# A change to a kernel

A Trainium2 kernel in raw Bass. Each change is traced through the code before it is run; then its result is given, and at the end why.

## The inputs

From the reference program:

~~~python
kernel_name = 'mk_adaln_ffn_d1_seqx_r4_8bed85'
~~~

The reference program's inputs, by name, type and shape:

~~~text
x: float32 [64, 64, 1024]
cond_128: float32 [64, 128]
fside_S_0: float32 [64]
L0_cond_weight: float32 [64, 16, 9]
L0_cond_c_weight: float32 [64, 128]
L0_ffn_gate: float32 [8, 16]
L0_ffn_kernel: float32 [1024, 1024]
L0_ffn_bias: float32 [1024]
L0_ffn_lora_A: float32 [16, 32, 1024]
L0_ffn_lora_B: float32 [16, 1024, 32]
L0_ffn_lora_A_shared: float32 [32, 1024]
L0_ffn_lora_B_shared: float32 [1024, 32]
~~~

## The kernel

This version passes the check below. Parts that the changes do not touch are left out, as marked.

~~~python
import numpy as np
import concourse.bass as bass
from concourse import mybir
from contextlib import ExitStack
F32 = mybir.dt.float32
F32R = mybir.dt.float32r
ALU = mybir.AluOpType
ACT = mybir.ActivationFunctionType
AX = mybir.AxisListType
P = 128
NS, C, L = 64, 64, 1024
D = 1024
G, CG, TAPS = 4, 16, 9
CD = 128
NL, R = 16, 32
NB = 8
SB = NS // NB
J = 8
CH, CL = 4, 4
MB = L // J + 1
HALO = TAPS // 2
KC = 8
R8, RQ = 8, R // 8
STACK = 3 * R
ROWS = STACK + 2
PAD = J - 1
WIN = 2 * J
XM = [0, 17, 33, 49, 66, 82, 98, 114, MB]
XC = len(XM) - 1
XH = 4
XSPLIT = XM[XH]
XLOAD = XSPLIT * J - HALO
# ... lines 33 to 45 stand in the diff
    ctx = ExitStack()
    with ctx:
        def sb(name, shape, dt=F32):
            return ctx.enter_context(nc.sbuf_tensor(name, shape, dt))
        def ps(name, shape):
            return ctx.enter_context(nc.psum_tensor(name, shape, F32))
        def sem(name):
            return ctx.enter_context(nc.semaphore(name))
        def early(*specs):
            with ExitStack() as own:
                return [own.enter_context(nc.sbuf_tensor(*s)) for s in specs]
        w_hi = sb("w_hi", [P, KC, D], F32R)
        w_raw, = early(("w_raw", [P, KC, D], F32))
        w_lo = sb("w_lo", [P, KC, D], F32R)
        y_hi0, y_lo0 = sb("y_hi0", [P, 2, KC, P], F32R), sb("y_lo0", [P, 2, KC, P], F32R)
        z_all, = early(("z_all", [C, WIN, CG, J], F32))
        as_st, bs_st, as_rep, bs_rep = early(("as_st", [P, KC, P], F32R), ("bs_st", [P, D], F32R),
                                             ("as_rep", [P, L], F32), ("bs_rep", [P, R, R], F32))
# ... lines 64 to 81 stand in the diff
            ("w_pad", [C, CG, PAD + TAPS + PAD], F32), ("cond_nat", [NS, CD], F32), ("cw_nat", [C, CD], F32),
            ("cond_t", [CD, NS], F32), ("cw_rep", [P, G, J, CG], F32), ("cbias", [1, C], F32),
            ("bias_rep", [1, G, J, CG], F32), ("ones", [1, NS], F32), ("gate_nat", [NB, NL], F32),
            ("gate_rep", [NB, NL, R8], F32), ("diag", [P, R8], F32))
# ... lines 86 to 93 stand in the diff
        spare = ps("spare", [P, 512])
        rank = ps("rank", [P, 512])
        ident_ready, halo_zero, pad_zero = sem("ident_ready"), sem("halo_zero"), sem("pad_zero")
        cw_in, cond_in, cbias_in, gate_in = sem("cw_in"), sem("cond_in"), sem("cbias_in"), sem("gate_in")
        as_in, bs_in, bias_in, bias_put = sem("as_in"), sem("bs_in"), sem("bias_in"), sem("bias_put")
        x_first = [sem(f"x_first{i}") for i in range(2)]
        kern_in = [sem(f"kern_in{ma}") for ma in range(4)]
        la_in, lb_in = [sem(f"la_in{q}") for q in range(RQ)], sem("lb_in")
        z_done, t_tr, thi_done, tlo_done = sem("z_done"), sem("t_tr"), sem("thi_done"), sem("tlo_done")
        cond_tr, cond_cp, cwrep_done, biasrep_done = sem("cond_tr"), sem("cond_cp"), sem("cwrep_done"), sem("biasrep_done")
        ctx_mm, ctx_done = sem("ctx_mm"), sem("ctx_done")
        gate_cp, gate_tr, diag_done, gmix_done = sem("gate_cp"), sem("gate_tr"), sem("diag_done"), sem("gmix_done")
        bs_turned, bs_hi, bs_lo = sem("bs_turned"), sem("bs_hi"), sem("bs_lo")
        as_hi, as_lo = sem("as_hi"), sem("as_lo")
        bias_split, ones_put = sem("bias_split"), sem("ones_put")
        w_mm, w_sum, whi_done, wlo_done = sem("w_mm"), sem("w_sum"), sem("whi_done"), sem("wlo_done")
# ... lines 110 to 116 stand in the diff
        ax_ready, ax_half, ax_summed = sem("ax_ready"), sem("ax_half"), sem("ax_summed")
        axhi_done, axlo_done = sem("axhi_done"), sem("axlo_done")
        tile_done, main_free = sem("tile_done"), sem("main_free")
        res_in = [sem(f"res_in{g}") for g in range(G)]
        stored = [sem(f"stored{g}") for g in range(G)]
# ... lines 122 to 142 stand in the diff
            at, end = ((0, XLOAD), (XLOAD, L))[half]
            for ch in chs:
                eng.dma_start(x_in[ch * 32:(ch + 1) * 32, :, HALO + at:HALO + end],
                              x_v[ch, 0:32, :, at:end]).then_inc(x_first[half], 16)
# ... lines 147 to 153 stand in the diff
        @block.sync
        def _(sp):
            sp.dma_start(cbias[:, :], cond_bias.rearrange("(a c) -> a c", a=1)).then_inc(cbias_in, 16)
# ... lines 157 to 183 left out
            def store(b, g):
                sp.wait_ge(main_free, b * G + (g + 1))
                put(b, g)
            def put(b, g):
                sp.dma_start(out_t[g, bass.ds(b * SB, SB)], res[:, g, :]).then_inc(stored[g], 16)
            sp.wait_ge(bs_hi, 1)
            sp.wait_ge(bs_lo, 1)
            load_res(0, 0)
# ... lines 192 to 198 stand in the diff
            for oh in range(2):
                for q, part in enumerate((be_hi, be_lo, be_hi)):
                    sp.dma_start(b_cur[q * R:(q + 1) * R, oh * 512:(oh + 1) * 512].bitcast(F32),
                                 part[oh * 64:oh * 64 + R, 0, :].bitcast(F32)).then_inc(b_first, 16)
            sp.wait_ge(be_hid, RQ)
            sp.wait_ge(be_lod, RQ)
# ... lines 205 to 245 left out
            for h in range(2):
                sp.wait_ge(main_free, NB * G + h)
                half = slice(h * 512, (h + 1) * 512)
# ... lines 249 to 252 left out
        def _(pool):
            nc.gpsimd.memset(ident[:, :], 0.0).then_inc(ident_ready, 1)
            pool.wait_ge(ident_ready, 1)
            nc.gpsimd.affine_select(out=ident[:, :], in_=ident[:, :], compare_op=ALU.not_equal, fill=1.0,
                                    base=0, pattern=[[-1, P]], channel_multiplier=1).then_inc(ident_ready, 1)
            nc.gpsimd.memset(ones[:, :], 1.0).then_inc(biasrep_done, 1)
            pool.wait_ge(cbias_in, 16)
            nc.gpsimd.tensor_copy(bias_rep[:, :, :, :], cbias[:, :].rearrange("a (g c) -> a g c", g=G)
# ... lines 261 to 286 stand in the diff
                                        ALU.subtract).then_inc(wlo_done, 1)
# ... lines 288 to 294 stand in the diff
                                    ALU.subtract).then_inc(bias_split, 1)
            pool.wait_ge(bias_split, 2)
            w_low(0)
            w_low(1)
# ... lines 299 to 307 stand in the diff
                pool.wait_ge(be_hid, b4 + 1)
                nc.gpsimd.tensor_tensor(be_lo[:, b4, :], be_raw[:, b4, :], be_hi[:, b4, :].bitcast(F32),
                                        ALU.subtract).then_inc(be_lod, 1)
# ... lines 311 to 324 stand in the diff
            x_low(2, 0, 1)
            unit(0, 1)
            with pool.Fori(1, NB - 1) as b:
                unit(b, 0)
                unit(b, 1)
            unit(NB - 1, 0, low=False)
        @block.scalar
        def _(act):
# ... lines 333 to 339 left out
            nc.scalar.activation(cond_t[:, :], rank[:, 0:NS], ACT.Copy).then_inc(cond_cp, 1)
            for w in range(2):
                act.wait_ge(t_tr, w + 1)
# ... lines 343 to 371 stand in the diff
            def a_high(b):
                nc.scalar.activation(a_part(0), a_row(b), ACT.Copy).then_inc(ahi_done, 1)
            def ax_high(u):
                act.wait_ge(ax_ready, u + 1)
                nc.scalar.activation(ax_sum[:, :], rank[R:2 * R, 0:2 * P], ACT.Copy).then_inc(ax_half, 1)
# ... lines 377 to 399 stand in the diff
                nc.scalar.activation(be_hi[:, b4, :], be_raw[:, b4, :], ACT.Copy).then_inc(be_hid, 1)
# ... lines 401 to 410 stand in the diff
                    ax_high(u)
# ... lines 412 to 425 stand in the diff
            unit(0, 1, rank_first=False)
            with act.Fori(1, NB - 1) as b:
                unit(b, 0)
                unit(b, 1)
            unit(NB - 1, 0, low=False)
            unit(NB - 1, 1, y=False, low=False)
        @block.vector
        def _(dve):
            nc.vector.memset(w_pad[:, :, 0:PAD], 0.0).then_inc(pad_zero, 1)
# ... lines 435 to 440 stand in the diff
            dve.wait_ge(cw_in, 16)
            wide = PAD + TAPS + PAD
            nc.vector.tensor_copy(z_all[:, :, :, :], bass.AP(w_pad[:, :, :].tensor, 0, [[CG * wide, C], [1, WIN], [wide, CG], [1, J]])
                                  ).then_inc(z_done, 1)
            dve.wait_ge(cond_cp, 1)
            nc.vector.tensor_copy(cw_rep[:, :, :, :], rank[:, NS:NS + C].rearrange("p (g c) -> p g c", g=G)
# ... lines 447 to 452 stand in the diff
                                        part.bitcast(F32), ALU.subtract).then_inc(tlo_done, 1)
            def x_turn(b, c):
                m0, m1 = XM[c], XM[c + 1]
                blocks = x_in[:, :, :].rearrange("p c (m j) -> p m c j", j=J)[:, m0:m1]
                nc.vector.transpose(x_tr[:, m0:m1, :, :].rearrange("p m n g -> p m (n g)"), blocks).then_inc(xt_done, 1)
            def x_turns(b, c0, c1):
# ... lines 459 to 466 stand in the diff
                u = b * 2 + h
                t, mh = order[i]
                dve.wait_ge(conv_ready, u * CT + (i + 1))
                if not (first and i < 2):
                    dve.wait_ge(y_turned, u * CT + (i - 1))
                term = ctx_all[:, 2 * h + t, bass.ds(b * SB, SB)].unsqueeze(1).broadcast_to([P, 64, SB])
                nc.vector.tensor_tensor(y_add[:, i % 2, :].rearrange("p (m n) -> p m n", n=SB),
                                        conv[i % 2][:, :].rearrange("p (m n) -> p m n", n=SB),
                                        term, ALU.add).then_inc(conv_free, 1)
                if first and i >= 2:
                    dve.wait_ge(y0_lo, i - 1)
                elif not first and isinstance(u, int) and u == 1 and i < 2:
                    dve.wait_ge(y0_lo, i + 3)
                elif not first:
                    dve.wait_ge(ylo_done, u * CT + (i - 1 - CT))
# ... lines 482 to 487 stand in the diff
                nc.vector.tensor_tensor(y_part(y_lo, 0, t, mh), y_stage[:, i % 2, :],
# ... lines 489 to 495 stand in the diff
                dve.wait_ge(kern_in[k // 2], 64)
                dve.wait_ge(w_mm, m + 1)
                nc.vector.tensor_tensor(w_raw[:, k, half], w_bank(m), w_raw[:, k, half], ALU.add).then_inc(w_sum, 1)
            def a_turn(q):
                dve.wait_ge(a_mm, q + 1)
                nc.vector.transpose(a_eff[:, :, :, q * R8:(q + 1) * R8].rearrange("p (h b) k r -> p h k b r", h=2),
                                    a_out(q)).then_inc(a_done, 1)
            def b_turn(s):
                dve.wait_ge(b_mm, s + 1)
# ... lines 505 to 511 stand in the diff
            t_low(0)
            t_low(1)
            x_first_low(0)
            dve.wait_ge(ctx_mm, 1)
            nc.vector.tensor_copy(ctx_all[:, :, :], rank[:, 256:512].rearrange("p (g n) -> p g n", g=G)).then_inc(ctx_done, 1)
            dve.wait_ge(bs_in, 48)
            nc.vector.transpose(bs_t[0:STACK, :].rearrange("r (p o) -> r o p", p=R), bs_rep[0:STACK, :, :]).then_inc(bs_turned, 1)
            dve.wait_ge(diag_done, 1)
            dve.wait_ge(gate_tr, 1)
            nc.vector.tensor_tensor(gmix[:, :, :], diag[:, :].unsqueeze(1).broadcast_to([P, NB, R8]),
                                    spare[:, 0:NB].unsqueeze(2).broadcast_to([P, NB, R8]), ALU.mult).then_inc(gmix_done, 1)
# ... lines 523 to 528 stand in the diff
            y_first_low(1)
            dve.wait_ge(x_first[1], 64)
# ... lines 531 to 543 left out
            y_tile(0, 0, 2, FIRST, first=True)
            y_first_low(2)
            w_add(6)
            w_add(7)
            y_tile(0, 0, 3, FIRST, first=True)
# ... lines 549 to 554 stand in the diff
            w_add(11)
            b_turn(2)
            b_turn(3)
            nc.vector.memset(x_in[:, :, 0:HALO], 0.0).then_inc(halo_zero, 1)
            nc.vector.memset(x_in[:, :, HALO + L:], 0.0).then_inc(halo_zero, 1)
# ... lines 560 to 564 left out
            def ax_steps(u):
                dve.wait_ge(ax_half, u + 1)
                nc.vector.tensor_tensor(ax_sum[:, :], rank[0:R, 0:2 * P], ax_sum[:, :], ALU.add).then_inc(ax_summed, 1)
                dve.wait_ge(axhi_done, u * 2 + 2)
                nc.vector.tensor_tensor(ax_st[2 * R:STACK, :], ax_sum[:, :],
                                        ax_st[0:R, :].bitcast(F32), ALU.subtract).then_inc(axlo_done, 1)
            def finish(b, g):
# ... lines 572 to 593 stand in the diff
            y_tile(0, 1, 3)
# ... lines 595 to 601 stand in the diff
            unit(NB - 1, 0, turn=False)
            unit(NB - 1, 1, y=False)
            dve.wait_ge(res_in[G - 1], NB * 16)
            for h in range(2):
                half = slice(h * 512, (h + 1) * 512)
                dve.wait_ge(tile_done, NB * G + h)
                nc.vector.tensor_tensor(res[:, G - 1, half], main[1][:, half], res[:, G - 1, half],
                                        ALU.add).then_inc(main_free, 1)
        @block.tensor
        def _(pe):
            mm = nc.tensor.matmul
# ... lines 613 to 617 left out
            for w in range(2):
                for s in range(J):
                    last = nc.tensor.transpose(main[0][:, (w * J + s) * C:(w * J + s + 1) * C],
# ... lines 621 to 626 left out
            for g in range(G):
                cols = rank[:, 256 + g * NS:256 + (g + 1) * NS]
                mm(cols, cw_rep[:, g, :, :].rearrange("p j c -> p (j c)"), cond_t[:, :], start=True, stop=False)
                last = mm(cols, bias_rep[:, g, :, :].rearrange("a j c -> a (j c)"), ones[:, :], start=False, stop=True)
            last.then_inc(ctx_mm, 1)
            def convolve(b, h, i, order=ORDER, first=False):
                u = b * 2 + h
                t, mh = order[i]
                if first:
                    pe.wait_ge(x0_hi, 2 * mh + (t + 1))
                else:
                    pe.wait_ge(xlo_done, u * 2 + (t + 1))
                if not (first and i < 2):
                    pe.wait_ge(conv_free, u * CT + (i - 1))
                n = 0
                for lhs, rhs in ((t_hi, x_hi), (t_hi, x_lo), (t_lo, x_hi)):
                    if first and rhs is x_lo:
                        pe.wait_ge((x0_lo, x0_pool)[t], mh + 1)
# ... lines 645 to 659 stand in the diff
                else:
                    pe.wait_ge(w_sum, m - 1)
                mm(w_bank(m), as_st[0:STACK, m // 2, :], bs_st[0:STACK, (m % 2) * 512:(m % 2 + 1) * 512],
                   start=True, stop=True).then_inc(w_mm, 1)
            def mix_a(q):
                pe.wait_ge(la_in[q], 16)
                if q < 2:
                    pe.wait_ge(gmix_done, 1)
# ... lines 668 to 678 stand in the diff
                    pe.wait_ge(conv_free, CT)
                    pe.wait_ge(lb_in, 16)
                else:
                    pe.wait_ge(b_turned, s - 1)
                for oh in range(2):
                    last = mm(conv[s % 2][oh * 64:(oh + 1) * 64, :], gmix[:, :, :].rearrange("p b r -> p (b r)"),
# ... lines 685 to 692 left out
            def lowrank(t, halves=(0, 1)):
                for n in halves:
                    last = mm(main[t][:, n * 512:(n + 1) * 512], ax_st[0:ROWS, t * P:(t + 1) * P],
                              b_half(n), start=False, stop=True)
                last.then_inc(tile_done, 1)
            def with_a(h):
                for k in range(KC):
                    lhs = a_cur[:, k, :, :].rearrange("p a r -> p (a r)")
                    for y in (y_hi, y_lo):
                        last = mm(rank[0:2 * R, 0:2 * P], lhs, y[h][:, :, k, :],
# ... lines 703 to 720 left out
            def chunk(k, tiles=(0, 1)):
                if 0 in tiles:
                    pe.wait_ge(y0_lo, 2 if k < 4 else 4)
# ... lines 724 to 729 stand in the diff
            convolve(0, 0, 2, FIRST, first=True)
            merge(6)
            merge(7)
            chunk(1)
            convolve(0, 0, 3, FIRST, first=True)
# ... lines 735 to 767 left out
            def unit(b, h, y=True, final=False, late=False):
                u = b * 2 + h
                nb, nh = (b, 1) if h == 0 else (b + 1, 0)
                pe.wait_ge(ylo_done, u * CT - 2)
                pe.wait_ge(main_free, u * 2 - 1)
                for k in range(4):
                    dense(h, 0, k)
                pe.wait_ge(ylo_done, u * CT)
                pe.wait_ge(acur_done, b + 1)
# ... lines 777 to 793 stand in the diff
                        for k in range(KC):
                            dense(h, 1, k, (n,))
                        lowrank(1, (n,))
                    return
# ... lines 798 to 809 stand in the diff
            with pe.Fori(1, NB - 1) as b:
                unit(b, 0)
                unit(b, 1)
            unit(NB - 1, 0)
            unit(NB - 1, 1, y=False, final=True)
# ... lines 815 to 829 left out
~~~

## The check

Each version is built for the chip and then run in the instruction-level simulator with its race detector on. The run must end, and the outputs must be finite and agree with the reference within bounds. A version can fail by a data race, a semaphore race, a deadlock, NaN or inf, wrong values, a read of memory that it has not written, or a refusal by the build. The simulator fills memory that was never written with NaN and refuses most reads of bytes that still belong to an earlier tile. The race detector takes semaphore waits and drains, with what follows from them, as order. Queue order serves between TensorE's matmuls and transposes, except in the row-tile case below; on another engine it does not order a compute instruction's write after an earlier compute instruction's read, whatever the distance. It also counts as data races, when nothing orders them, two engines on one PSUM bank and 32-partition quadrant, reads included; two matmuls from different row tiles of one tiling mode into one bank and quadrant; and two Pool instructions in which different Q7 cores both read or both write the same 16 partitions, the cores being counted from each operand's start partition. A wait on an engine's compute instruction covers its earlier compute instructions. Most reads of SBUF or PSUM bytes last written under another tensor's name are refused, padding included.

## Change 1, to the kernel above

~~~diff
--- before.py
+++ after.py
@@ -33,13 +33,16 @@
 FIRST = ((0, 0), (1, 0), (0, 1), (1, 1))
 ORDER = ((0, 0), (0, 1), (1, 0), (1, 1))
 CT = 4
+NP = MB // 2
+FT = 6
+SUM, EVEN, ODD = range(3)
 def adaln_ffn(nc, x, cond, cond_bias, conv_w, cond_w, gate, kern, bias,
               lora_a, lora_b, lora_as, lora_bs, out):
     b_scratch = nc.dram_tensor("b_scratch", [2, NB, R, D], F32, kind="Internal").ap()
     x_v = x.rearrange("n (g ch cl) l -> ch (n g) cl l", g=G, ch=CH)
     x_t = x.rearrange("n (g co) l -> g n co l", g=G)
     out_t = out.rearrange("n (g co) l -> g n co l", g=G)
-    kern_v = kern.rearrange("(ma mm jh jl) d -> ma jh mm (jl d)", ma=4, mm=32, jh=4)
+    kern_v = kern.rearrange("(i m e h l) d -> i e h m (l d)", i=2, m=32, e=2, h=4)
     la_v = lora_a.rearrange("n (r q) l -> (n r) q l", q=RQ)
     lb_v = lora_b.rearrange("n (o8 ol) r -> (n o8) (ol r)", o8=R8)
     bias_v = bias.rearrange("(o8 oh ol) -> oh o8 ol", o8=R8, oh=2)
@@ -64,18 +67,20 @@
         y_hi1, y_lo1 = sb("y_hi1", [P, 2, KC, P], F32R), sb("y_lo1", [P, 2, KC, P], F32R)
         bs_t, bias_nat, bias_hi, bias_lo = early(("bs_t", [P, D], F32), ("bias_nat", [16, 64], F32),
                                                  ("bias_hi", [16, 64], F32R), ("bias_lo", [16, 64], F32R))
+        _, t01_raw = early(("res_front3", [P, 2, D], F32), ("t01_raw", [P, G, J, CG], F32))
         _, be_raw = early(("res_front", [P, 2, D], F32), ("be_raw", [P, RQ, 512], F32))
         _, be_lo = early(("res_front2", [P, 2, D], F32), ("be_lo", [P, RQ, 512], F32R))
         res = sb("res", [P, G, D])
         la, = early(("la", [P, RQ, L], F32))
-        be_hi = sb("be_hi", [P, RQ, 512], F32R)
+        be_hi, = early(("be_hi", [P, RQ, 512], F32R))
+        xd_hi, xd_lo = sb("xd_hi", [P, 2, NP, SB], F32R), sb("xd_lo", [P, 2, NP, SB], F32R)
         ax_st, ax_sum = sb("ax_st", [P, 2 * P], F32R), sb("ax_sum", [R, 2 * P])
         a_cur = sb("a_cur", [P, KC, 2, R], F32R)
-        sb("front_rest", [P, D])
+        t01_hi, t01_lo = sb("t01_hi", [P, G, J, CG], F32R), sb("t01_lo", [P, G, J, CG], F32R)
         lb, = early(("lb", [P, 2, 2048], F32))
         x_in = sb("x_in", [P, CL, L + 2 * HALO])
-        x_tr = sb("x_tr", [P, MB, SB, G])
-        x_hi, x_lo = sb("x_hi", [P, 2, MB, SB], F32R), sb("x_lo", [P, 2, MB, SB], F32R)
+        x_tr = sb("x_tr", [P, MB + 1, SB, G])
+        x_hi, x_lo = sb("x_hi", [P, 2, 2, NP + 1, SB], F32R), sb("x_lo", [P, 2, 2, NP + 1, SB], F32R)
         t_hi, t_lo = sb("t_hi", [P, G, WIN, CG], F32R), sb("t_lo", [P, G, WIN, CG], F32R)
         y_add, y_stage = sb("y_add", [P, 2, 512]), sb("y_stage", [P, 2, 512])
         (w_pad, cond_nat, cw_nat, cond_t, cw_rep, cbias, bias_rep, ones, gate_nat, gate_rep, diag) = early(
@@ -86,8 +91,8 @@
         a_eff = sb("a_eff", [P, NB, KC, R])
         b_cur = sb("b_cur", [P, D], F32R)
         ctx_all = sb("ctx_all", [P, G, NS])
-        ident = sb("ident", [P, P])
-        gmix = sb("gmix", [P, NB, R8])
+        ident, gmix = early(("ident", [P, P], F32), ("gmix", [P, NB, R8], F32))
+        xd = sb("xd", [P, NP, SB])
         y_hi, y_lo = (y_hi0, y_hi1), (y_lo0, y_lo1)
         main = [ps(f"main{i}", [P, D]) for i in range(2)]
         conv = [ps(f"conv{i}", [P, 512]) for i in range(2)]
@@ -110,7 +115,8 @@
         a_mm, a_done, b_mm, b_turned = sem("a_mm"), sem("a_done"), sem("b_mm"), sem("b_turned")
         be_hid, be_lod, be_out, b_first = sem("be_hid"), sem("be_lod"), sem("be_out"), sem("b_first")
         x0_hi, x0_lo, x0_pool, y0_lo = sem("x0_hi"), sem("x0_lo"), sem("x0_pool"), sem("y0_lo")
-        x_loaded, xt_done, xhi_done, xlo_done = sem("x_loaded"), sem("xt_done"), sem("xhi_done"), sem("xlo_done")
+        t01_copied, t01_sum, t01_split = sem("t01_copied"), sem("t01_sum"), sem("t01_split")
+        x_loaded, xt_done, xd_done, xhi_done, xlo_done = sem("x_loaded"), sem("xt_done"), sem("xd_done"), sem("xhi_done"), sem("xlo_done")
         conv_ready, conv_free = sem("conv_ready"), sem("conv_free")
         y_turned, yhi_done, ylo_done = sem("y_turned"), sem("yhi_done"), sem("ylo_done")
         ahi_done, acur_done, b_loaded = sem("ahi_done"), sem("acur_done"), sem("b_loaded")
@@ -122,21 +128,33 @@
         block = ctx.enter_context(nc.Block())
         def y_part(y, h, t, mh):
             return y[h][:, t, 4 * mh:4 * mh + 4, :].rearrange("p k s -> p (k s)")
+        def y_parity(y, h, t, e):
+            return y[h][:, t].rearrange("p (i e l) s -> p e i (l s)", i=2, e=2)[:, e]
+        def y_staged(e):
+            return y_stage[:, e, :].rearrange("p (i f) -> p i f", i=2)
+        def x_raw(g, i0=0, i1=NP + 1):
+            return x_tr[:, 2 * i0:2 * i1, :, g].rearrange("p (i e) n -> p e i n", e=2)
+        def x_block(e, i0, g):
+            return x_tr[:, 2 * i0 + e:2 * i0 + e + 2 * NP - 1:2, :, g]
+        def x_half(half):
+            return ((0, XSPLIT // 2), (XSPLIT // 2, NP + 1))[half]
         def x_part(t, half):
-            m0, m1 = ((0, XSPLIT), (XSPLIT, MB))[half]
-            return t[:, m0:m1, :]
+            i0, i1 = x_half(half)
+            return t[:, :, i0:i1, :]
         def a_row(b):
             return a_eff[:, bass.ds(b, 1), :, :].rearrange("p a k (q r) -> p (a k) q r", q=RQ)
         def a_part(i):
             return a_cur[:, :, i, :].rearrange("p k (r q) -> p k q r", q=RQ)
         def b_half(n):
             return b_cur[0:ROWS, :].rearrange("p (oh o8 ol) -> p o8 oh ol", oh=2, o8=R8)[:, 4 * n:4 * n + 4]
-        def ordered(t, jl):
-            return t.rearrange("p (q l) (h m) -> p q l h m", l=2, h=4)[:, :, jl]
-        def natural(t, jl):
-            return t.rearrange("p (q m h l) -> p q h m l", m=32, h=4, l=2)[:, :, :, :, jl]
+        def ordered(t, i, jl):
+            return t.rearrange("p (i e l) (h m) -> p i e l h m", i=2, e=2, h=4)[:, i, :, jl]
+        def natural(t, i, jl):
+            return t.rearrange("p (i m e h l) -> p i e h m l", i=2, m=32, e=2, h=4)[:, i, :, :, :, jl]
         def w_bank(m):
             return (spare, rank)[m % 2][:, :]
+        def f_bank(part):
+            return (conv[0], conv[1], spare)[part][:, :]
         def a_out(q):
             return main[1][:, (q % 2) * 512:(q % 2 + 1) * 512].rearrange("p (b k m) -> p b k m", b=2, m=32)
         def load_first(eng, half, chs):
@@ -147,7 +165,7 @@
         def load_w(eng, ma):
             for jh in range(4):
                 eng.dma_start(w_raw[jh * 32:(jh + 1) * 32, 2 * ma:2 * ma + 2, :].rearrange("m j d -> m (j d)"),
-                              kern_v[ma, jh]).then_inc(kern_in[ma], 16)
+                              kern_v[ma // 2, ma % 2, jh]).then_inc(kern_in[ma], 16)
         def load_shared(eng, q):
             eng.dma_start(as_rep[q * R:(q + 1) * R, :], lora_as).then_inc(as_in, 16)
             eng.dma_start(bs_rep[q * R:(q + 1) * R, :, :], lora_bs.rearrange("(p o) r -> p o r", p=R)).then_inc(bs_in, 16)
@@ -192,7 +210,7 @@
             sp.wait_ge(bias_put, 32)
             load_res(0, 1)
             sp.wait_ge(b_mm, RQ)
-            sp.wait_ge(halo_zero, 4)
+            sp.wait_ge(halo_zero, 5)
             load_x(1)
             sp.wait_ge(be_hid, 1)
             sp.wait_ge(be_lod, 1)
@@ -261,26 +279,38 @@
                                   .unsqueeze(2).broadcast_to([1, G, J, CG])).then_inc(biasrep_done, 1)
             def x_first_low(half):
                 pool.wait_ge(x0_hi, 2 * half + 2)
-                nc.gpsimd.tensor_tensor(x_part(x_lo[:, 1], half), x_part(x_tr[:, :, :, 1], half),
+                nc.gpsimd.tensor_tensor(x_part(x_lo[:, 1], half), x_raw(1, *x_half(half)),
                                         x_part(x_hi[:, 1], half).bitcast(F32), ALU.subtract).then_inc(x0_pool, 1)
             x_first_low(0)
             pool.wait_ge(x0_pool, 1)
-            for jl in range(2):
-                pool.wait_ge(as_hi, jl + 1)
-                nc.gpsimd.tensor_tensor(ordered(as_st[2 * R:STACK], jl), natural(as_rep[2 * R:STACK, :], jl),
-                                        ordered(as_st[2 * R:STACK], jl).bitcast(F32), ALU.subtract).then_inc(as_lo, 1)
+            for n in range(4):
+                i, jl = n // 2, n % 2
+                pool.wait_ge(as_hi, n + 1)
+                nc.gpsimd.tensor_tensor(ordered(as_st[2 * R:STACK], i, jl), natural(as_rep[2 * R:STACK, :], i, jl),
+                                        ordered(as_st[2 * R:STACK], i, jl).bitcast(F32), ALU.subtract).then_inc(as_lo, 1)
             pool.wait_ge(bs_hi, 1)
             nc.gpsimd.tensor_tensor(bs_st[R:2 * R, :], bs_t[R:2 * R, :], bs_st[R:2 * R, :].bitcast(F32),
                                     ALU.subtract).then_inc(bs_lo, 1)
-            def x_low(u, h, t, count=1):
-                pool.wait_ge(xhi_done, u * 2 + (t + 1))
-                nc.gpsimd.tensor_tensor(x_lo[:, t], x_tr[:, :, :, 2 * h + t], x_hi[:, t].bitcast(F32),
-                                        ALU.subtract).then_inc(xlo_done, count)
-            def y_low(u, h, i, order=ORDER):
-                t, mh = order[i]
+            def x_low_second(t):
+                pool.wait_ge(xhi_done, t + 1)
+                nc.gpsimd.tensor_tensor(x_lo[:, t], x_raw(2 + t), x_hi[:, t].bitcast(F32),
+                                        ALU.subtract).then_inc(xlo_done, 1)
+            def x_low(u, h, t):
+                pool.wait_ge(xhi_done, u * 4 + (2 * t - 5))
+                nc.gpsimd.tensor_tensor(xd_lo[:, t], xd[:, :, :], xd_hi[:, t].bitcast(F32), ALU.subtract).then_inc(xlo_done, 1)
+                pool.wait_ge(xhi_done, u * 4 + (2 * t - 4))
+                nc.gpsimd.tensor_tensor(x_lo[:, t, :, 0:NP], x_raw(2 * h + t, 0, NP), x_hi[:, t, :, 0:NP].bitcast(F32),
+                                        ALU.subtract).then_inc(xlo_done, 1)
+            def y_low_second(i):
+                t, mh = ORDER[i]
+                pool.wait_ge(yhi_done, CT + i + 1)
+                nc.gpsimd.tensor_tensor(y_part(y_lo, 1, t, mh), y_stage[:, i % 2, :],
+                                        y_part(y_hi, 1, t, mh).bitcast(F32), ALU.subtract).then_inc(ylo_done, 1)
+            def y_low(u, h, i):
+                t, e = i // 2, i % 2
                 pool.wait_ge(yhi_done, u * CT + (i + 1))
-                nc.gpsimd.tensor_tensor(y_part(y_lo, h, t, mh), y_stage[:, i % 2, :],
-                                        y_part(y_hi, h, t, mh).bitcast(F32), ALU.subtract).then_inc(ylo_done, 1)
+                nc.gpsimd.tensor_tensor(y_parity(y_lo, h, t, e), y_staged(e),
+                                        y_parity(y_hi, h, t, e).bitcast(F32), ALU.subtract).then_inc(ylo_done, 1)
             def w_low(k):
                 pool.wait_ge(whi_done, k + 1)
                 nc.gpsimd.tensor_tensor(w_lo[:, k, :], w_raw[:, k, :], w_hi[:, k, :].bitcast(F32),
@@ -288,7 +318,7 @@
             def a_low(b):
                 pool.wait_ge(ahi_done, b + 1)
                 nc.gpsimd.tensor_tensor(a_part(1), a_row(b), a_part(0).bitcast(F32), ALU.subtract).then_inc(acur_done, 1)
-            pool.wait_ge(as_lo, 2)
+            pool.wait_ge(as_lo, 4)
             pool.wait_ge(bs_lo, 1)
             pool.wait_ge(bias_split, 1)
             nc.gpsimd.tensor_tensor(bias_lo[:, :], bias_nat[:, :], bias_hi[:, :].bitcast(F32),
@@ -299,9 +329,9 @@
             x_first_low(1)
             w_low(2)
             w_low(3)
-            x_low(1, 1, 0, count=3)
+            x_low_second(0)
             w_low(4)
-            x_low(1, 1, 1)
+            x_low_second(1)
             a_low(0)
             w_low(5)
             for b4 in range(RQ):
@@ -311,14 +341,15 @@
             w_low(6)
             w_low(7)
             for i in range(CT):
-                y_low(1, 1, i)
+                y_low_second(i)
             def unit(b, h, y=True, low=True):
                 u = b * 2 + h
                 if y:
-                    for i in range(CT):
-                        y_low(u + 1, 1 - h, i)
-                        if low and i >= 2:
-                            x_low(u + 2, h, i - 2)
+                    for t in range(2):
+                        y_low(u + 1, 1 - h, 2 * t)
+                        y_low(u + 1, 1 - h, 2 * t + 1)
+                        if low:
+                            x_low(u + 2, h, t)
                 if low and h == 1:
                     a_low(b + 1)
             x_low(2, 0, 0)
@@ -343,29 +374,44 @@
                 nc.scalar.activation(t_hi[:, :, w * J:(w + 1) * J, :].rearrange("p g s c -> p s g c"),
                                      main[0][:, w * 512:(w + 1) * 512].rearrange("p (s g c) -> p s g c", s=J, g=G),
                                      ACT.Copy).then_inc(thi_done, 1)
+            nc.scalar.activation(t01_raw[:, :, :, :].rearrange("p g s c -> p s g c"),
+                                 main[0][:, 512:1024].rearrange("p (s g c) -> p s g c", s=J, g=G), ACT.Copy).then_inc(t01_copied, 1)
             act.wait_ge(gate_in, 16)
             nc.scalar.activation(gate_rep[:, :, :], gate_nat[:, :].unsqueeze(2).broadcast_to([NB, NL, R8]),
                                  ACT.Copy).then_inc(gate_cp, 1)
             def x_first_high(half):
                 act.wait_ge(xt_done, (half + 1) * XH)
                 for t in range(2):
-                    nc.scalar.activation(x_part(x_hi[:, t], half), x_part(x_tr[:, :, :, t], half), ACT.Copy).then_inc(x0_hi, 1)
+                    nc.scalar.activation(x_part(x_hi[:, t], half), x_raw(t, *x_half(half)), ACT.Copy).then_inc(x0_hi, 1)
             x_first_high(0)
             act.wait_ge(as_in, 48)
-            for jl in range(2):
-                nc.scalar.activation(ordered(as_st[0:STACK], jl), natural(as_rep[0:STACK, :], jl),
+            for n in range(4):
+                i, jl = n // 2, n % 2
+                nc.scalar.activation(ordered(as_st[0:STACK], i, jl), natural(as_rep[0:STACK, :], i, jl),
                                      ACT.Copy).then_inc(as_hi, 1)
             act.wait_ge(bs_turned, 1)
             nc.scalar.activation(bs_st[0:STACK, :], bs_t[0:STACK, :], ACT.Copy).then_inc(bs_hi, 1)
             act.wait_ge(bias_in, 32)
             nc.scalar.activation(bias_hi[:, :], bias_nat[:, :], ACT.Copy).then_inc(bias_split, 1)
-            def y_high(u, h, i, order=ORDER):
+            def y_high_first(u, i, order):
                 t, mh = order[i]
+                act.wait_ge(y_turned, u * CT + i + 1)
+                nc.scalar.activation(y_part(y_hi, u, t, mh), y_stage[:, i % 2, :], ACT.Copy).then_inc(yhi_done, 1)
+            def y_high(u, h, i):
+                t, e = i // 2, i % 2
                 act.wait_ge(y_turned, u * CT + (i + 1))
-                nc.scalar.activation(y_part(y_hi, h, t, mh), y_stage[:, i % 2, :], ACT.Copy).then_inc(yhi_done, 1)
+                nc.scalar.activation(y_parity(y_hi, h, t, e), y_staged(e), ACT.Copy).then_inc(yhi_done, 1)
             def x_high(u, h, t):
-                act.wait_ge(conv_ready, u * CT + (2 * t + 2 - CT))
-                nc.scalar.activation(x_hi[:, t], x_tr[:, :, :, 2 * h + t], ACT.Copy).then_inc(xhi_done, 1)
+                if isinstance(u, int) and u == 2:
+                    act.wait_ge(conv_ready, 2 * CT)
+                    act.wait_ge(b_first, 96)
+                    act.wait_ge(be_out, 128)
+                else:
+                    act.wait_ge(conv_ready, u * FT + (3 * t - 7))
+                act.wait_ge(xd_done, u * 4 + (2 * t - 7))
+                nc.scalar.activation(xd_hi[:, t], xd[:, :, :], ACT.Copy).then_inc(xhi_done, 1)
+                act.wait_ge(xd_done, u * 4 + (2 * t - 6))
+                nc.scalar.activation(x_hi[:, t, :, 0:NP], x_raw(2 * h + t, 0, NP), ACT.Copy).then_inc(xhi_done, 1)
             def w_high(k):
                 act.wait_ge(w_sum, 2 * k + 2)
                 nc.scalar.activation(w_hi[:, k, :], w_raw[:, k, :], ACT.Copy).then_inc(whi_done, 1)
@@ -377,23 +423,26 @@
                 act.wait_ge(ax_summed, u + 1)
                 for q in range(2):
                     nc.scalar.activation(ax_st[q * R:(q + 1) * R, :], ax_sum[:, :], ACT.Copy).then_inc(axhi_done, 1)
-            def x_high_first(t, count):
+            def x_high_second(t):
                 act.wait_ge(conv_ready, t + 3)
-                nc.scalar.activation(x_hi[:, t], x_tr[:, :, :, 2 + t], ACT.Copy).then_inc(xhi_done, count)
-            y_high(0, 0, 0, FIRST)
-            y_high(0, 0, 1, FIRST)
+                nc.scalar.activation(x_hi[:, t], x_raw(2 + t), ACT.Copy).then_inc(xhi_done, 1)
+            y_high_first(0, 0, FIRST)
+            y_high_first(0, 1, FIRST)
             w_high(0)
             w_high(1)
             x_first_high(1)
             w_high(2)
             act.wait_ge(a_done, RQ)
             a_high(0)
-            y_high(0, 0, 2, FIRST)
+            act.wait_ge(a_mm, RQ)
+            act.wait_ge(t01_sum, 1)
+            nc.scalar.activation(t01_hi[:, :, :, :], t01_raw[:, :, :, :], ACT.Copy).then_inc(t01_split, 1)
+            y_high_first(0, 2, FIRST)
             w_high(3)
-            x_high_first(0, 3)
-            y_high(0, 0, 3, FIRST)
+            x_high_second(0)
+            y_high_first(0, 3, FIRST)
             w_high(4)
-            x_high_first(1, 1)
+            x_high_second(1)
             w_high(5)
             act.wait_ge(b_turned, RQ)
             for b4 in range(RQ):
@@ -401,10 +450,10 @@
             w_high(6)
             w_high(7)
             act.wait_ge(w_mm, 2 * KC)
-            y_high(1, 1, 0)
-            y_high(1, 1, 1)
+            y_high_first(1, 0, ORDER)
+            y_high_first(1, 1, ORDER)
             ax_high(0)
-            y_high(1, 1, 2)
+            y_high_first(1, 2, ORDER)
             def unit(b, h, y=True, low=True, rank_first=True):
                 u = b * 2 + h
                 if rank_first:
@@ -412,14 +461,12 @@
                 if low and h == 1:
                     a_high(b + 1)
                 if y:
-                    for i in range(CT):
-                        y_high(u + 1, 1 - h, i)
-                        if low and i >= 2:
-                            if h == 0 and i == 2:
-                                act.wait_ge(xt_done, b * XC + 2 * XC)
-                            x_high(u + 2, h, i - 2)
-            y_high(1, 1, 3)
-            act.wait_ge(xt_done, 2 * XC)
+                    for t in range(2):
+                        y_high(u + 1, 1 - h, 2 * t)
+                        y_high(u + 1, 1 - h, 2 * t + 1)
+                        if low:
+                            x_high(u + 2, h, t)
+            y_high_first(1, 3, ORDER)
             x_high(2, 0, 0)
             ax_high(1)
             x_high(2, 0, 1)
@@ -435,6 +482,7 @@
             nc.vector.memset(w_pad[:, :, PAD + TAPS:], 0.0).then_inc(pad_zero, 1)
             nc.vector.memset(x_in[:, :, 0:HALO], 0.0).then_inc(halo_zero, 1)
             nc.vector.memset(x_in[:, :, HALO + L:], 0.0).then_inc(halo_zero, 1)
+            nc.vector.memset(x_tr[:, MB:, :, :], 0.0).then_inc(halo_zero, 1)
             dve.wait_ge(ident_ready, 2)
             nc.vector.tensor_reduce(diag[:, :], ident[:, :].rearrange("p (n r) -> p r n", r=R8), AX.X, ALU.add).then_inc(diag_done, 1)
             dve.wait_ge(pad_zero, 2)
@@ -447,6 +495,8 @@
                                   .unsqueeze(2).broadcast_to([P, G, J, CG])).then_inc(cwrep_done, 1)
             def t_low(w):
                 dve.wait_ge(thi_done, w + 1)
+                if w == 1:
+                    dve.wait_ge(t01_copied, 1)
                 part = t_hi[:, :, w * J:(w + 1) * J, :].rearrange("p g s c -> p s g c")
                 nc.vector.tensor_tensor(t_lo[:, :, w * J:(w + 1) * J, :].rearrange("p g s c -> p s g c"),
                                         main[0][:, w * 512:(w + 1) * 512].rearrange("p (s g c) -> p s g c", s=J, g=G),
@@ -459,8 +509,8 @@
                 if c0 == 0:
                     dve.wait_ge(x_loaded, b * 64)
                     if isinstance(b, int) and b == 1:
-                        dve.wait_ge(halo_zero, 4)
-                    dve.wait_ge(xlo_done, b * 4)
+                        dve.wait_ge(halo_zero, 5)
+                    dve.wait_ge(xlo_done, b * 8 - 6)
                 for c in range(c0, c1):
                     x_turn(b, c)
             def y_tile(b, h, i, order=ORDER, first=False):
@@ -482,6 +532,30 @@
                 dve.wait_ge(conv_free, u * CT + (i + 1))
                 nc.vector.transpose(y_stage[:, i % 2, :].rearrange("p (a l n c) -> p a n l c", a=2, l=2, n=SB),
                                     y_add[:, i % 2, :].rearrange("p (a m n) -> p a n m", a=2, n=SB)).then_inc(y_turned, 1)
+            def x_diff(u, b, h, t):
+                g = 2 * h + t
+                dve.wait_ge(xt_done, b * XC + XC)
+                dve.wait_ge(xlo_done, u * 4 + (2 * t - 7))
+                nc.vector.tensor_tensor(xd[:, :, :], x_block(0, 1, g), x_block(1, 0, g), ALU.subtract).then_inc(xd_done, 1)
+                dve.wait_ge(xd_done, u * 4 + (2 * t - 7))
+                nc.vector.tensor_tensor(x_block(0, 0, g), x_block(0, 0, g), x_block(1, 0, g), ALU.subtract).then_inc(xd_done, 1)
+            def y_pair(b, h, t):
+                u = b * 2 + h
+                at = 3 * t - 4
+                term = ctx_all[:, 2 * h + t, bass.ds(b * SB, SB)].unsqueeze(1).broadcast_to([P, NP, SB])
+                dve.wait_ge(conv_ready, u * FT + (at + 1))
+                dve.wait_ge(y_turned, u * CT + 2 * t)
+                nc.vector.tensor_tensor(y_add[:, 1, :].rearrange("p (m n) -> p m n", n=SB),
+                                        f_bank(SUM).rearrange("p (m n) -> p m n", n=SB), term, ALU.add).then_inc(conv_free, 1)
+                for e, part in enumerate((EVEN, ODD)):
+                    dve.wait_ge(conv_ready, u * FT + (at + 2 + e))
+                    dve.wait_ge(conv_free, u * FT + (at + 1 + e))
+                    nc.vector.tensor_tensor(y_add[:, e, :], f_bank(part), y_add[:, 1, :], ALU.add).then_inc(conv_free, 1)
+                for e in range(2):
+                    dve.wait_ge(conv_free, u * FT + (at + 2 + e))
+                    dve.wait_ge(ylo_done, u * CT + (2 * t + e - 5))
+                    nc.vector.transpose(y_stage[:, e, :].rearrange("p (a l n c) -> p a n l c", a=2, l=2, n=SB),
+                                        y_add[:, e, :].rearrange("p (a m n) -> p a n m", a=2, n=SB)).then_inc(y_turned, 1)
             def y_first_low(i):
                 t, mh = FIRST[i]
                 dve.wait_ge(yhi_done, i + 1)
@@ -489,7 +563,7 @@
                                         y_part(y_hi, 0, t, mh).bitcast(F32), ALU.subtract).then_inc(y0_lo, 1)
             def x_first_low(half):
                 dve.wait_ge(x0_hi, 2 * half + 1)
-                nc.vector.tensor_tensor(x_part(x_lo[:, 0], half), x_part(x_tr[:, :, :, 0], half),
+                nc.vector.tensor_tensor(x_part(x_lo[:, 0], half), x_raw(0, *x_half(half)),
                                         x_part(x_hi[:, 0], half).bitcast(F32), ALU.subtract).then_inc(x0_lo, 1)
             def w_add(m):
                 k, half = m // 2, slice((m % 2) * 512, (m % 2 + 1) * 512)
@@ -505,7 +579,7 @@
                 nc.vector.transpose(
                     be_raw[:, :, :].rearrange("p b (o i) -> p i b o", o=R8)[:, s * 16:(s + 1) * 16],
                     conv[s % 2][:, :].rearrange("p (i r) -> p i r", r=R)).then_inc(b_turned, 1)
-            dve.wait_ge(halo_zero, 2)
+            dve.wait_ge(halo_zero, 3)
             dve.wait_ge(x_first[0], 64)
             for c in range(XH):
                 x_turn(0, c)
@@ -523,6 +597,9 @@
             dve.wait_ge(ctx_done, 1)
             y_tile(0, 0, 0, FIRST, first=True)
             y_tile(0, 0, 1, FIRST, first=True)
+            nc.vector.tensor_tensor(t01_raw[:, :, :, :].rearrange("p g s c -> p s g c"),
+                                    main[0][:, 0:512].rearrange("p (s g c) -> p s g c", s=J, g=G),
+                                    t01_raw[:, :, :, :].rearrange("p g s c -> p s g c"), ALU.add).then_inc(t01_sum, 1)
             w_add(0)
             w_add(1)
             y_first_low(0)
@@ -549,6 +626,10 @@
             w_add(8)
             w_add(9)
             y_first_low(3)
+            dve.wait_ge(t01_split, 1)
+            nc.vector.tensor_tensor(t01_lo[:, :, :, :], t01_raw[:, :, :, :], t01_hi[:, :, :, :].bitcast(F32),
+                                    ALU.subtract).then_inc(t01_split, 1)
+            dve.wait_ge(t01_split, 2)
             b_turn(0)
             b_turn(1)
             w_add(10)
@@ -572,22 +653,23 @@
                 dve.wait_ge(tile_done, b * G + (g + 1))
                 dve.wait_ge(res_in[g], b * 16 + 16)
                 nc.vector.tensor_tensor(res[:, g, :], main[g % 2][:, :], res[:, g, :], ALU.add).then_inc(main_free, 1)
-            def unit(b, h, y=True, turn=True):
+            def unit(b, h, y=True, turn=True, begun=False):
                 u = b * 2 + h
-                ax_steps(u)
                 nb, nh = (b, 1) if h == 0 else (b + 1, 0)
+                if not begun:
+                    ax_steps(u)
                 if y:
-                    y_tile(nb, nh, 0)
+                    y_pair(nb, nh, 0)
                 if turn and h == 0:
-                    x_turns(b + 1, 0, 4)
+                    x_turns(b + 1, 0, XC)
+                finish(b, 2 * h)
+                if turn:
+                    x_diff(u + 2, b + 1, h, 0)
                 if y:
-                    y_tile(nb, nh, 1)
-                if turn and h == 0:
-                    x_turns(b + 1, 4, XC)
-                finish(b, 2 * h)
+                    y_pair(nb, nh, 1)
+                if turn:
+                    x_diff(u + 2, b + 1, h, 1)
                 if y:
-                    y_tile(nb, nh, 2)
-                    y_tile(nb, nh, 3)
                     finish(b, 2 * h + 1)
             ax_steps(0)
             y_tile(0, 1, 2)
@@ -595,7 +677,10 @@
             finish(0, 0)
             finish(0, 1)
             x_turns(1, 0, XC)
-            unit(0, 1)
+            x_diff(2, 1, 0, 0)
+            ax_steps(1)
+            x_diff(2, 1, 0, 1)
+            unit(0, 1, begun=True)
             with dve.Fori(1, NB - 1) as b:
                 unit(b, 0)
                 unit(b, 1)
@@ -645,15 +730,37 @@
                     if first and lhs is t_lo:
                         pe.wait_ge(tlo_done, 2)
                     for w in range(2):
-                        rows = slice(mh * 64 + w, mh * 64 + w + 64)
                         at = J - J * w
-                        last = mm(conv[i % 2][:, :], lhs[:, 2 * h + t, at:at + J, :].rearrange("p s c -> p (s c)"),
-                                  rhs[:, t, rows, :].rearrange("p m n -> p (m n)"), start=n == 0, stop=n == 5)
-                        n += 1
+                        for e in range(2):
+                            i0 = mh * 32 + (e + w) // 2
+                            last = mm(conv[i % 2][:, e * 256:(e + 1) * 256],
+                                      lhs[:, 2 * h + t, at:at + J, :].rearrange("p s c -> p (s c)"),
+                                      rhs[:, t, (e + w) % 2, i0:i0 + 32, :].rearrange("p m n -> p (m n)"),
+                                      start=n == 0, stop=n == 11)
+                            n += 1
                 last.then_inc(conv_ready, 1)
+            def fast(b, h, t):
+                u = b * 2 + h
+                g = 2 * h + t
+                taps = [(tt[:, g, at:at + J, :].rearrange("p s c -> p (s c)"), tl[:, g, at:at + J, :].rearrange("p s c -> p (s c)"))
+                        for tt, tl, at in ((t01_hi, t01_lo, 0), (t_hi, t_lo, J), (t_hi, t_lo, 0))]
+                blocks = [tuple(v.rearrange("p m n -> p (m n)") for v in pair)
+                          for pair in ((x_hi[:, t, 1, 0:NP, :], x_lo[:, t, 1, 0:NP, :]),
+                                       (x_hi[:, t, 0, 0:NP, :], x_lo[:, t, 0, 0:NP, :]), (xd_hi[:, t], xd_lo[:, t]))]
+                pe.wait_ge(xlo_done, u * 4 + (2 * t - 4))
+                if isinstance(u, int) and u == 2 and t == 0:
+                    pe.wait_ge(conv_free, 2 * CT)
+                    pe.wait_ge(t01_split, 2)
+                for part in (SUM, EVEN, ODD):
+                    if not (isinstance(u, int) and u == 2 and t == 0):
+                        pe.wait_ge(conv_free, u * FT + (3 * t - 6 + part))
+                    (t_h, t_l), (x_h, x_l) = taps[part], blocks[part]
+                    mm(f_bank(part), t_h, x_h, start=True, stop=False)
+                    mm(f_bank(part), t_h, x_l, start=False, stop=False)
+                    mm(f_bank(part), t_l, x_h, start=False, stop=True).then_inc(conv_ready, 1)
             def merge(m):
                 if m < 2:
-                    pe.wait_ge(as_lo, 2)
+                    pe.wait_ge(as_lo, 4)
                     pe.wait_ge(bs_lo, 1)
                     pe.wait_ge(gmix_done, 1)
                     pe.wait_ge(ctx_done, 1)
@@ -668,11 +775,12 @@
                 else:
                     pe.wait_ge(a_done, q - 1)
                 for bh in range(2):
-                    for jh in range(4):
-                        last = mm(a_out(q)[jh * 32:(jh + 1) * 32, bh].rearrange("p k m -> p (k m)"),
-                                  gmix[:, bh * 4:bh * 4 + 4, :].rearrange("p b r -> p (b r)"),
-                                  la[:, q, :].rearrange("p (a m h l) -> p a l m h", a=4, m=32, h=4)[:, :, :, :, jh],
-                                  start=True, stop=True)
+                    for i in range(2):
+                        for jh in range(4):
+                            last = mm(a_out(q)[jh * 32:(jh + 1) * 32, bh, 4 * i:4 * i + 4].rearrange("p k m -> p (k m)"),
+                                      gmix[:, bh * 4:bh * 4 + 4, :].rearrange("p b r -> p (b r)"),
+                                      la[:, q, :].rearrange("p (i m e h l) -> p i e l m h", i=2, m=32, e=2, h=4)[:, i, :, :, :, jh],
+                                      start=True, stop=True)
                 last.then_inc(a_mm, 1)
             def mix_b(s):
                 if s < 2:
@@ -724,6 +832,7 @@
                     pe.wait_ge(wlo_done, k + 1)
                 for t in tiles:
                     dense(0, t, k)
+            pe.wait_ge(t01_sum, 1)
             chunk(0, (0,))
             pe.wait_ge(a_done, RQ)
             chunk(0, (1,))
@@ -777,17 +886,13 @@
                 pe.wait_ge(ax_summed, u)
                 with_a(h)
                 if y and not late:
-                    convolve(nb, nh, 0)
+                    fast(nb, nh, 0)
                 for k in range(4, KC):
                     dense(h, 0, k)
-                if y and late:
-                    convolve(nb, nh, 0)
                 pe.wait_ge(axlo_done, u + 1)
                 if not (isinstance(b, int) and b == 0):
                     pe.wait_ge(b_loaded, b * 48)
                 lowrank(0)
-                if y:
-                    convolve(nb, nh, 1)
                 pe.wait_ge(main_free, u * 2)
                 if final:
                     for n in range(2):
@@ -798,12 +903,12 @@
                 for k in range(3):
                     dense(h, 1, k)
                 if y:
-                    convolve(nb, nh, 2)
-                for k in range(3, 6):
+                    fast(nb, nh, 0 if late else 1)
+                for k in range(3, 5):
                     dense(h, 1, k)
-                if y:
-                    convolve(nb, nh, 3)
-                for k in range(6, KC):
+                if y and late:
+                    fast(nb, nh, 1)
+                for k in range(5, KC):
                     dense(h, 1, k)
                 lowrank(1)
             unit(0, 1, late=True)
~~~

### Trace

1. The diff, hunk by hunk.
- Constants `NP`=64, `FT`=6; `kern_v` becomes (i m e h l).
- Allocations: `t01_raw` under `res`; `be_hi` made early with `xd_hi/xd_lo` over it; `t01_hi/lo` replace `front_rest`; `x_tr` gains a block; `x_hi/x_lo` are split by parity; `ident, gmix` are early with `xd` over them.
- Semaphores: `t01_copied`, `t01_sum`, `t01_split`, `xd_done`.
- Helpers for parity views; `f_bank` = conv0, conv1, spare.
- `load_w`, and `halo_zero` 4 to 5.
- Pool: four-part `as_lo`, `x_low_second`, new `x_low`, parity `y_low`.
- ACT: the t01 copies, new `x_high`, `y_high`, `x_high_second`.
- DVE: `x_tr` memset, `t_low` wait, `x_diff`, `y_pair`, t01 sum and low part, new `unit`.
- PE: `convolve` inner loops, `fast`, `merge` wait, `mix_a`, t01 wait, `unit`.

2. Space. In bytes per partition: `w_hi`, `w_lo` 65536; the four y tensors 32768; `res` 16384. From `la`'s start: `xd_hi`+`xd_lo` 8192, `ax_st`+`ax_sum` 2048, `a_cur` 2048, t01 pair 4096, which is 16384, exactly `la`. Then `x_in` 16512, `x_tr` 130*8*4*4 = 16640, `x_hi`+`x_lo` 2*8320 = 16640, t pair 8192, `y_add`+`y_stage` 8192, `a_eff` 8192, `b_cur` 4096, `ctx_all` 1024, `xd` 2048. The sum is 212608. The Trainium skill's SBUF page gives about 208 KiB usable, about 212,800 bytes. It fits by about 200 bytes. PSUM is unchanged at 8 banks.

3. Overlays. Does `xd_hi` overwrite a live `be_hi`? `act.wait_ge(b_first, 96)` covers the six first copies, and `act.wait_ge(be_out, 128)` is consistent with eight scratch copies whose issue lines are left out. Pool's `be_lo` read is ordered through SP's `be_lod` wait ahead of those copies. `t01_hi` covers `la[:, 3, 0:512]`; `act.wait_ge(a_mm, RQ)` closes its PE readers. `t01_raw` sits at 8 KiB in `res`, on `be_raw[:, 0]`; `dve.wait_ge(t01_split, 2)` comes before `b_turn(0)`. `xd` over `gmix`: DVE has passed every `b_mm` wait by then. These close.

4. The padding block. `x_raw` reads up to block 129, and `nc.vector.memset(x_tr[:, MB:, :, :], 0.0)` writes it. `dve.wait_ge(halo_zero, 3)` precedes the first turn, and ACT's `xt_done` wait follows. Total increments are 3+2 = 5, matching both waits for 5.

5. Algebra. Let A be the taps at J and B those at 0. SUM gives (A+B)x(2i+1). EVEN adds A(x(2i)-x(2i+1)) and ODD adds B(x(2i+2)-x(2i+1)). `x_block(0, 1, g)` is blocks 2..128, and it is read before the in-place subtraction, held by `dve.wait_ge(xd_done, u * 4 + (2 * t - 7))` = 1 at u=2. The position ((32i+m)*2+e)*8+2h+l agrees with `kern_v`, `natural` and `mix_a`. This is sound.

6. The t01 sum. ACT copies main[0] bank 1, and `t_low(1)` waits for `t01_copied`, so DVE and ACT do not meet there. The PE's `pe.wait_ge(t01_sum, 1)` stands before `chunk(0, (0,))` overwrites main[0]. This closes.

7. Counts of the steady loop. `conv_free` is 8 before u=2, and 6u-4 at u=2 is 8. `y_pair` waits for 6u-4+3t+1 first, which is consistent. For u=2, t=0, e=0, `ylo_done` asks 4u-5 = 3, which is the third low part of u=1 and the last reader of stage 0. `xhi_done` starts u=2 at 2, since `x_high_second` adds 1 twice; `x_low(2,0,0)` asks 8-5 = 3, the first new increment. These agree with a base of 2.

8. The base of `xlo_done`. Before the change, `x_low(1, 1, 0, count=3)` followed by `x_low(1, 1, 1)` brought it to 3 and then 4. Now `x_low_second` is:
`nc.gpsimd.tensor_tensor(x_lo[:, t], x_raw(2 + t), ...).then_inc(xlo_done, 1)`
Two calls bring it to 1 and then 2. The new users match: `x_turns(1)` asks b*8-6 = 2, and `fast` at u=2, t=0 asks 8-4 = 4, the value after the first `x_low` pair. Does every old user match too?

9. `convolve` still holds, above the hunk that begins at old line 645:
`pe.wait_ge(xlo_done, u * 2 + (t + 1))`
No hunk alters it. The hunk offsets agree: after the hunk at old line 595 the new file is 85 lines ahead, and the next hunk is 645 to 730, also 85. For block (0,1), u = 1, so the waits are 3 for t=0 and 4 for t=1. These are exactly the values the removed `count=3` supplied.

10. Are those convolutions still run? The PE's calls for (0,1) lie in left-out lines, which the diff does not change. DVE still runs `y_tile(0, 1, 2)` and `y_tile(0, 1, 3)`, each waiting on `conv_ready` at u*CT+(i+1) = 7 and 8. `fast` at u=2 waits for `conv_free` 8, and ACT still has `y_high_first(1, i, ORDER)`. So four u=1 convolutions are required. A `first=True` call would wait for the x0 semaphores of the other channel groups, and would leave the old `count=3` without purpose.

11. Could a later increment lift `xlo_done` from 2 to 3? The next one is Pool's `x_low(2, 0, 0)`, which first does `pool.wait_ge(xhi_done, 3)`. That third increment is ACT's `x_high(2, 0, 0)`, which begins with `act.wait_ge(conv_ready, 2 * CT)`, that is 8. `conv_ready` stands at 4 after the (0,0) tiles. It gains 5 to 8 only from `convolve(0, 1, 0..3)`, the first of which waits for `xlo_done` at 3. Pool is also held earlier, by `y_low_second` waiting for `yhi_done` 5, itself downstream of that convolution. The cycle is closed: PE waits on Pool, Pool on ACT, ACT on PE. No other instruction increments `xlo_done`.

12. Remaining places, briefly. Parity halves in `convolve` use disjoint columns of one bank, with one `start` at n=0 and `stop` at n=11. The second half's first write finds clear bits and overwrites, as the Trainium skill's PSUM page states. `mix_a` uses single-matmul groups. `spare` is free before `fast`, because the chunk waits follow the last `w_sum`. No earlier fault appears.

13. Weighing. The missed rebase in `convolve` stops the PE on every schedule at the first (0,1) convolution, before any steady-loop code runs. The narrow space margin is the only item that could come sooner, and it adds up to a fit. The forecast is a deadlock on `xlo_done` >= 3 with only 2 available.

Verdict before the run: it deadlocks (chance of passing: 4 in 100).

### Result

The version deadlocked.

~~~text
DeadlockException: Deadlock detected!
simulate(): machine quiescent with 24 timeline(s) still parked — deadlock:
  core 0 I-123: parked on SemWait { wait: SyncWait { sync_type: semaphore, id: 181, ant_name: Some("main_free"), wait_mode: sem_ge_imm, wait_value: Some(1), wait_reg: None }, receive_overhead_ns: 0 }
  core 0 I-1609: parked on SemWait { wait: SyncWait { sync_type: semaphore, id: 166, ant_name: Some("xlo_done"), wait_mode: sem_ge_imm, wait_value: Some(3), wait_reg: None }, receive_overhead_ns: 12 }
  core 0 I-360: parked on SemWait { wait: SyncWait { sync_type: semaphore, id: 170, ant_name: Some("yhi_done"), wait_mode: sem_ge_imm, wait_value: Some(5), wait_reg: None }, receive_overhead_ns: 35 }
[cut]
~~~

## Trying a fix

Steps 8 to 11 found this fault. I-1609, parked on `xlo_done` at 3, is the PE wait in `convolve` of step 9; I-360, on `yhi_done` at 5, is Pool's `y_low_second(0)`. The list is cut. The wait has to count from the new base: `t + 1`.

~~~diff
--- before.py
+++ after.py
@@ -721,5 +721,5 @@
                     pe.wait_ge(x0_hi, 2 * mh + (t + 1))
                 else:
-                    pe.wait_ge(xlo_done, u * 2 + (t + 1))
+                    pe.wait_ge(xlo_done, t + 1)
                 if not (first and i < 2):
                     pe.wait_ge(conv_free, u * CT + (i - 1))
~~~

The patched branch serves only block (0, 1), whose low parts now bring `xlo_done` to 1 and 2, so each wait covers exactly its own `x_low_second`. No total of semaphores or bytes moves. The counts of `fast`, `y_pair`, `x_diff`, `x_high` and `x_low` agree from u = 2 on. The risk is a second fault in the steady loop or in the overlays over `be_hi`, which the deadlock kept from running; a pass is the likelier outcome. Chance of passing: 76 in 100.

The patched version deadlocked.

~~~text
DeadlockException: Deadlock detected!
simulate(): machine quiescent with 5 timeline(s) still parked — deadlock:
  The program has branches, so an instruction said to be still to come may never run.
  Core 0: DVE is stuck at I-1298 (EventSemaphore, just before kernel.py:539): xt_done (Sem163) is 64 and must be >= 72. Everything found on this core that adds to it has run; DVE I-1078 (StreamTranspose, kernel.py:507) is the last in program order.
  Core 0: PL is stuck at I-2539 (EventSemaphore, just after kernel.py:312): barrier_Pool_Activation_PE_DVE_SP_gather (Sem96) is 2 and must be >= 4. SP I-2536 (Drain) would add 1, but comes 5 instructions after I-292, where SP is stuck; 1 more instruction would add to it.
[cut]
~~~

### A second try, on top of the first

The first fault is gone: `xlo_done` is no longer named, and the run reaches the last batch, where a second fault shows that the first one hid. DVE is stuck on `xt_done` at 64, must be >= 72; all that adds to it has run. With `XC` = 8, batches 0 to 7 give 64. `x_diff` waits for `b * XC + XC`, so 72 means its batch is 8, past `NB - 1`. It comes from `unit(NB - 1, 1, y=False)`, where `turn` stays True. Before the change `turn` acted only with `h == 0`; the change put the `x_diff` calls under plain `if turn`. SP is stuck at I-292, likely behind DVE's missing `main_free`, which holds Pool's barrier; the list is cut. The repair must give that last unit `turn=False`, as its neighbour has. Lowering the wait would not do: the batch to be differenced does not exist.

~~~diff
--- before.py
+++ after.py
@@ -686,5 +686,5 @@
                 unit(b, 1)
             unit(NB - 1, 0, turn=False)
-            unit(NB - 1, 1, y=False)
+            unit(NB - 1, 1, y=False, turn=False)
             dve.wait_ge(res_in[G - 1], NB * 16)
             for h in range(2):
~~~

The last unit now runs `ax_steps(15)` and `finish(7, 2)`, then goes on to the two halves of the last tile. The differences of u = 15 are already made in `unit(6, 1)`, so none is lost: `xd_done` ends at 56 and `xlo_done` at 58, the `fast` wait for u = 15, t = 1 being 58. The steady loop has now run to its end without a stop reported. What remains is a wrong value or a race reported only at the end. Chance of passing: 88 in 100.

The patched version passed the check.

The run confirms both patches together in the simulator, not on a chip: the first was run alone, `turn=False` never was. They cure both deadlocks. No order is added and nothing of the change is given up, since the differences for u = 15 are made in `unit(6, 1)`. The first try's sentence that the counts of `x_diff` agree from u = 2 on holds only up to u = 15: its call for u = 17 asked for `xt_done` at 72. That the first patch's branch serves only block (0, 1) rests on PE calls in left-out lines. The second try's place for SP, behind `main_free`, leans on left-out lines and stays unconfirmed. No other printed place needs mending.

## Why change 1 failed

The rule is from the code: a wait can be met only by increments that its own completion does not feed. Before the change, `count=3` protected these lines, since it set the base that `u * 2 + (t + 1)` counts from.

The second deadlock has its own rule: a wait's count must not pass what the whole program adds. Formerly `turn` acted only with `h == 0`, which made the default harmless in the last unit.

A chip would hang too: the increments that could meet the first wait stand behind it, and those that the second needs do not exist.

The trace in hindsight. The forecast was right, and steps 8, 9 and 11 decided it. The space sum of step 2 also recounts, and since the build reached simulation, that margin did not refuse it. Step 10 rested on left-out PE calls for (0,1), inferred from DVE's waits at 7 and 8; the parked wait in `convolve` bears them out. Its remark that a `first=True` call would leave `count=3` without purpose was false, since the old `x_turns(1, ...)` also waited for `xlo_done` at 4. The trace did not follow the last unit, and so missed the `x_diff` that the default `turn` lets through. The patched version has neither fault.

To carry over. When a change removes an increment's enlarged count or renumbers a semaphore, recompute every wait on it, those in unaltered functions included. When a flag comes to guard new work, run the last trip with its default value.
